# Embedding lookup, pairwise dot interactions and a three-layer MLP

A Trainium2 kernel in raw Bass, and a series of changes to it. Each change is traced through the code, then its result is given.

For 512 samples the kernel looks up 27 embedding rows: GpSimd gathers 20 of them by indirect DMA into a six-deep ring `raw`, and the tensor engine picks the other 7 by multiplying a one-hot matrix with a table split into `tab_hi` and `tab_lo`. The scalar engine brings the transposed gathers and the picked rows from PSUM into `emb`, whose 32 columns per sample are 27 features and 5 of zero padding. The `dots` matmuls form all pairwise products for groups of 32 samples, the scalar and vector engines copy them to `dots`, and three matmul layers per 128 samples end in `y_sb`. The scalar, vector and tensor engines walk one list made by `plan()`, and each hand-over between engines or DMAs is a counted semaphore.

## The inputs

The reference program's inputs, by name, type and shape:

~~~text
dense_ctx: float32 [512, 16]
ids: int32 [512, 27]
tbl_0: float32 [1250, 128]
tbl_1: float32 [1250, 128]
tbl_2: float32 [1000, 128]
tbl_3: float32 [1000, 128]
tbl_4: float32 [125000, 128]
tbl_5: float32 [12500, 128]
tbl_6: float32 [1000, 128]
tbl_7: float32 [1000, 128]
tbl_8: float32 [1250, 128]
tbl_9: float32 [12500, 128]
tbl_10: float32 [1000, 128]
tbl_11: float32 [1000, 128]
tbl_12: float32 [12500, 128]
tbl_13: float32 [1250, 128]
tbl_14: float32 [12500, 128]
tbl_15: float32 [1000, 128]
tbl_16: float32 [12500, 128]
tbl_17: float32 [12500, 128]
tbl_18: float32 [1000, 128]
tbl_19: float32 [1250, 128]
tbl_20: float32 [1250, 128]
tbl_21: float32 [1000, 128]
tbl_22: float32 [12500, 128]
tbl_23: float32 [1250, 128]
tbl_24: float32 [12500, 128]
tbl_25: float32 [1000, 128]
tbl_26: float32 [1250, 128]
W_top1: float32 [367, 512]
b_top1: float32 [512]
W_top2: float32 [512, 256]
b_top2: float32 [256]
W_top3: float32 [256, 1]
~~~

## The kernel

This version passes the check below.

~~~python
import numpy as np
TABLE_ROWS = [1250, 1250, 1000, 1000, 125000, 12500, 1000, 1000, 1250, 12500, 1000, 1000, 12500, 1250,
              12500, 1000, 12500, 12500, 1000, 1250, 1250, 1000, 12500, 1250, 12500, 1000, 1250]
FEATURES = len(TABLE_ROWS)
BATCH, EMBED, DENSE, HID1, HID2 = 512, 128, 16, 512, 256
PICKED_ROWS = 1000
PICKED = [f for f, rows in enumerate(TABLE_ROWS) if rows == PICKED_ROWS][:7]
FETCHED = [f for f in range(FEATURES) if f not in PICKED]
SLOTS = FETCHED + PICKED
PICKS = len(PICKED)
QUAD = 32
GROUP = 32
GROUPS = BATCH // GROUP
PER_FETCH = 128 // GROUP
FETCHES = len(FETCHED) // PER_FETCH
TILE = 128
TILES = BATCH // TILE
GROUPS_PER_TILE = TILE // GROUP
SET = 4
SETS = GROUP // SET
STEPS = 7
PICK_K = 125
PICK_CHUNKS = PICKED_ROWS // PICK_K
CHUNKS1, CHUNKS2 = HID1 // 128, HID2 // 128
RAW_RING = 6
TABLE_RING = 2
def plan():
    order = []
    for n in range(PICKS):
        order.append(("pick", n))
        if n >= 1:
            order.append(("turn", n - 1))
    turned = PICKS - 1
    after = []
    for g in range(GROUPS):
        while turned < GROUPS and turned <= g + max(1, 6 - g // 2):
            order.append(("turn", turned))
            turned += 1
        order.append(("dots", g))
        if after:
            order.append(after.pop(0))
        if g % GROUPS_PER_TILE == GROUPS_PER_TILE - 1:
            t = g // GROUPS_PER_TILE
            after += [("layer1", t), ("layer2", t), ("layer3", t)]
    return order + after
def build(nc, table, fetch_ids, fetch_base, pick_ids, pick_tables, pick_rows, dense, w1, b1, w2, b2, w3, y):
    import concourse.bass as bass
    from concourse import mybir
    from contextlib import ExitStack
    F32, F32R, I32 = mybir.dt.float32, mybir.dt.float32r, mybir.dt.int32
    ALU, ACT = mybir.AluOpType, mybir.ActivationFunctionType
    ctx = ExitStack()
    with ctx:
        def sb(name, shape, dt=F32):
            return ctx.enter_context(nc.sbuf_tensor(name, shape, dt))
        def pb(name, shape):
            return ctx.enter_context(nc.psum_tensor(name, shape, F32))
        def sem(name):
            return ctx.enter_context(nc.semaphore(name))
        ids_sb = sb("ids_sb", [128, GROUPS * FETCHES], I32)
        base_sb = sb("base_sb", [128, GROUPS * FETCHES], I32)
        rows_sb = sb("rows_sb", [128, GROUPS * FETCHES], I32)
        raw = sb("raw", [128, RAW_RING, FETCHES, EMBED])
        pick_ids_sb = sb("pick_ids_sb", [128, PICKS, BATCH], I32)
        pick_rows_sb = sb("pick_rows_sb", [128, PICK_CHUNKS])
        tab = sb("tab", [128, TABLE_RING, PICK_CHUNKS * EMBED])
        tab_hi = sb("tab_hi", [128, TABLE_RING, PICK_CHUNKS * EMBED], F32R)
        tab_lo = sb("tab_lo", [128, TABLE_RING, PICK_CHUNKS * EMBED], F32R)
        onehot = sb("onehot", [128, PICK_CHUNKS, BATCH], F32R)
        emb = sb("emb", [128, BATCH, QUAD])
        dots = sb("dots", [128, STEPS, BATCH])
        w1_sb = sb("w1_sb", [128, STEPS, HID1])
        w2_sb = sb("w2_sb", [128, CHUNKS1, HID2])
        w3_sb = sb("w3_sb", [128, CHUNKS2])
        b1_sb = sb("b1_sb", [128, CHUNKS1])
        b2_sb = sb("b2_sb", [128, CHUNKS2])
        ident = sb("ident", [128, 128])
        h1 = sb("h1", [128, CHUNKS1, TILE])
        h2 = sb("h2", [128, CHUNKS2, TILE])
        y_sb = sb("y_sb", [1, BATCH])
        turn_ps = pb("turn_ps", [128, 2, 512])
        dots_ps = pb("dots_ps", [128, 4, 512])
        acc_ps = pb("acc_ps", [128, 2, 512])
        ids_in = sem("ids_in")
        rows_ready = sem("rows_ready")
        ident_ready = sem("ident_ready")
        raw_in = [sem(f"raw_in{r}") for r in range(RAW_RING)]
        pick_rows_in = sem("pick_rows_in")
        pick_ids_in = [sem(f"pick_ids_in{n}") for n in range(PICKS)]
        tab_in = [sem(f"tab_in{r}") for r in range(TABLE_RING)]
        hi_ready = sem("hi_ready")
        lo_ready = sem("lo_ready")
        onehot_ready = sem("onehot_ready")
        onehot_used = sem("onehot_used")
        pick_out = sem("pick_out")
        turned_a = sem("turned_a")
        turned_b = sem("turned_b")
        turn_out_a = sem("turn_out_a")
        turn_out_b = sem("turn_out_b")
        pad_zero = sem("pad_zero")
        dense_zero = sem("dense_zero")
        dense_in = sem("dense_in")
        w1_in = sem("w1_in")
        w23_in = sem("w23_in")
        dotted = sem("dotted")
        dots_out_act = sem("dots_out_act")
        dots_out_dve = sem("dots_out_dve")
        layer1_a = sem("layer1_a")
        layer1_b = sem("layer1_b")
        h1_a = sem("h1_a")
        h1_b = sem("h1_b")
        layer2_done = sem("layer2_done")
        h2_ready = sem("h2_ready")
        layer3_done = sem("layer3_done")
        y_ready = sem("y_ready")
        y_written = sem("y_written")
        FIRST_FETCHES = 3
        order = plan()
        COLS = SET * FEATURES
        def turn_out(engine_copy, g, bank):
            a, b = (0, FIRST_FETCHES) if bank == 0 else (FIRST_FETCHES, FETCHES)
            src = turn_ps[:, bank, 0:(b - a) * 128].rearrange("p (f s) -> p f s", s=GROUP)
            dst = emb[:, g * GROUP:(g + 1) * GROUP, PER_FETCH * a:PER_FETCH * b].rearrange("p s f -> p f s")
            return engine_copy(dst, src)
        def dots_out(engine_copy, g, s):
            half = 2 * (g % 2)
            for c in range(4):
                n = STEPS if c < 3 else FEATURES - 3 * STEPS
                src = dots_ps[QUAD * s:QUAD * (s + 1), half:half + 2, 0:4 * COLS].rearrange(
                    "p b (q x) -> p b q x", q=4)[:, :, :, FEATURES * s + STEPS * c:FEATURES * s + STEPS * c + n]
                dst = dots[QUAD * c:QUAD * (c + 1), 0:n, g * GROUP:(g + 1) * GROUP].rearrange(
                    "p t (b q s) -> p b q t s", b=2, q=4)[:, :, :, :, s]
                last = engine_copy(dst, src)
            return last
        block = ctx.enter_context(nc.Block())
        @block.sync
        def _(sp):
            sp.dma_start(ids_sb[:, :], fetch_ids).then_inc(ids_in, 16)
            sp.dma_start(base_sb[:, :], fetch_base).then_inc(ids_in, 16)
            sp.dma_start(pick_rows_sb[:, :], pick_rows).then_inc(pick_rows_in, 16)
            for n in range(PICKS):
                sp.dma_start(pick_ids_sb[:, n, :], pick_ids[n:n + 1, :].broadcast_to([128, BATCH])).then_inc(pick_ids_in[n], 16)
                if n >= TABLE_RING:
                    sp.wait_ge(lo_ready, n - TABLE_RING + 1)
                    sp.wait_ge(hi_ready, n - TABLE_RING + 1)
                rows = pick_tables[n].rearrange("(p c) d -> p (c d)", c=PICK_CHUNKS)
                sp.dma_start(tab[0:120, n % TABLE_RING, :], rows[0:120, :]).then_inc(tab_in[n % TABLE_RING], 16)
                sp.dma_start(tab[120:PICK_K, n % TABLE_RING, :], rows[120:PICK_K, :]).then_inc(tab_in[n % TABLE_RING], 16)
                if n == 2:
                    sp.dma_start(w1_sb[:, :, :], w1).then_inc(w1_in, 16)
            sp.dma_start(w2_sb[:, :, :], w2.rearrange("(c p) n -> p c n", p=128)).then_inc(w23_in, 16)
            sp.dma_start(w3_sb[:, :], w3).then_inc(w23_in, 16)
            sp.dma_start(b1_sb[:, :], b1).then_inc(w23_in, 16)
            sp.dma_start(b2_sb[:, :], b2).then_inc(w23_in, 16)
            sp.wait_ge(dense_zero, 1)
            sp.dma_start(dots[3 * QUAD:3 * QUAD + DENSE, STEPS - 1, :], dense).then_inc(dense_in, 16)
            sp.wait_ge(y_ready, TILES)
            sp.dma_start(y, y_sb[:, :]).then_inc(y_written, 16)
            sp.wait_ge(y_written, 16)
        @block.gpsimd
        def _(pool):
            nc.gpsimd.memset(ident[:, :], 0.0).then_inc(ident_ready, 1)
            pool.wait_ge(ident_ready, 1)
            nc.gpsimd.affine_select(out=ident[:, :], in_=ident[:, :], compare_op=ALU.not_equal, fill=1.0, base=0,
                                    pattern=[[-1, 128]], channel_multiplier=1).then_inc(ident_ready, 1)
            pool.wait_ge(rows_ready, 1)
            for g in range(GROUPS):
                if g >= RAW_RING:
                    pool.wait_ge(turned_b, g - RAW_RING + 1)
                for k in range(FETCHES):
                    at = g * FETCHES + k
                    pool.indirect_dma_start(raw[:, g % RAW_RING, k, :], None, table,
                                            bass.IndirectOffsetOnAxis(rows_sb[:, at:at + 1], 0)).then_inc(
                                                raw_in[g % RAW_RING], 16)
        @block.vector
        def _(dve):
            dve.wait_ge(ids_in, 32)
            nc.vector.tensor_tensor(rows_sb[:, :], ids_sb[:, :], base_sb[:, :], ALU.add).then_inc(rows_ready, 1)
            nc.vector.memset(dots[3 * QUAD:4 * QUAD, STEPS - 1, :], 0.0).then_inc(dense_zero, 1)
            dve.wait_ge(pick_rows_in, 16)
            for kind, n in order:
                if kind == "pick":
                    dve.wait_ge(pick_ids_in[n], 16)
                    for c in range(PICK_CHUNKS):
                        if n >= 1:
                            dve.wait_ge(onehot_used, (n - 1) * PICK_CHUNKS + c + 1)
                        nc.vector.tensor_scalar(onehot[0:PICK_K, c, :], pick_ids_sb[0:PICK_K, n, :],
                                                pick_rows_sb[0:PICK_K, c:c + 1], None, ALU.is_equal).then_inc(onehot_ready, 1)
                        if c == 0:
                            dve.wait_ge(hi_ready, n + 1)
                            dve.wait_ge(tab_in[n % TABLE_RING], 32 * (n // TABLE_RING + 1))
                            if n >= TABLE_RING:
                                dve.wait_ge(onehot_used, PICK_CHUNKS * (n - TABLE_RING + 1))
                            nc.vector.tensor_tensor(tab_lo[0:PICK_K, n % TABLE_RING, :], tab[0:PICK_K, n % TABLE_RING, :],
                                                    tab_hi[0:PICK_K, n % TABLE_RING, :].bitcast(F32), ALU.subtract).then_inc(lo_ready, 1)
                    if n == 1:
                        nc.vector.memset(emb[:, :, FEATURES:QUAD], 0.0).then_inc(pad_zero, 1)
                elif kind == "dots":
                    dve.wait_ge(dotted, n + 1)
                    dots_out(nc.vector.tensor_copy, n, 2)
                    dots_out(nc.vector.tensor_copy, n, 3).then_inc(dots_out_dve, 1)
                elif kind == "layer1":
                    if n == 0:
                        dve.wait_ge(w23_in, 64)
                    if n >= 1:
                        dve.wait_ge(layer2_done, n)
                    dve.wait_ge(layer1_b, n + 1)
                    for m in (2, 3):
                        last = nc.vector.tensor_scalar(h1[:, m, :], acc_ps[:, 1, 128 * (m - 2):128 * (m - 1)],
                                                       b1_sb[:, m:m + 1], 0.0, ALU.add, ALU.max)
                    last.then_inc(h1_b, 1)
        @block.scalar
        def _(act):
            for kind, n in order:
                if kind == "pick":
                    act.wait_ge(tab_in[n % TABLE_RING], 32 * (n // TABLE_RING + 1))
                    if n >= TABLE_RING:
                        act.wait_ge(onehot_used, PICK_CHUNKS * (n - TABLE_RING + 1))
                    nc.scalar.copy(tab_hi[0:PICK_K, n % TABLE_RING, :], tab[0:PICK_K, n % TABLE_RING, :]).then_inc(hi_ready, 1)
                    if n >= 1:
                        act.wait_ge(onehot_used, PICK_CHUNKS * n)
                        nc.scalar.copy(emb[:, :, len(FETCHED) + n - 1], acc_ps[:, (n - 1) % 2, :]).then_inc(pick_out, 1)
                elif kind == "turn":
                    act.wait_ge(turned_a, n + 1)
                    turn_out(nc.scalar.copy, n, 0).then_inc(turn_out_a, 1)
                    act.wait_ge(turned_b, n + 1)
                    turn_out(nc.scalar.copy, n, 1).then_inc(turn_out_b, 1)
                    if n == PICKS - 2:
                        act.wait_ge(onehot_used, PICK_CHUNKS * PICKS)
                        nc.scalar.copy(emb[:, :, FEATURES - 1], acc_ps[:, (PICKS - 1) % 2, :]).then_inc(pick_out, 1)
                elif kind == "dots":
                    act.wait_ge(dotted, n + 1)
                    dots_out(nc.scalar.copy, n, 0)
                    dots_out(nc.scalar.copy, n, 1).then_inc(dots_out_act, 1)
                elif kind == "layer1":
                    if n == 0:
                        act.wait_ge(w23_in, 64)
                    if n >= 1:
                        act.wait_ge(layer2_done, n)
                    act.wait_ge(layer1_a, n + 1)
                    for m in (0, 1):
                        last = nc.scalar.activation(h1[:, m, :], acc_ps[:, 0, 128 * m:128 * (m + 1)], ACT.Relu,
                                                    bias=b1_sb[:, m:m + 1])
                    last.then_inc(h1_a, 1)
                elif kind == "layer2":
                    if n >= 1:
                        act.wait_ge(layer3_done, n)
                    act.wait_ge(layer2_done, n + 1)
                    for m in range(CHUNKS2):
                        last = nc.scalar.activation(h2[:, m, :], acc_ps[:, 0, 128 * m:128 * (m + 1)], ACT.Relu,
                                                    bias=b2_sb[:, m:m + 1])
                    last.then_inc(h2_ready, 1)
                else:
                    act.wait_ge(layer3_done, n + 1)
                    nc.scalar.copy(y_sb[:, n * TILE:(n + 1) * TILE], acc_ps[0:1, 1, 0:TILE]).then_inc(y_ready, 1)
        @block.tensor
        def _(pe):
            for kind, n in order:
                if kind == "pick":
                    pe.wait_ge(hi_ready, n + 1)
                    pe.wait_ge(lo_ready, n + 1)
                    if n >= 2:
                        pe.wait_ge(pick_out, n - 1)
                    for c in range(PICK_CHUNKS):
                        pe.wait_ge(onehot_ready, n * PICK_CHUNKS + c + 1)
                        nc.tensor.matmul(acc_ps[:, n % 2, :], tab_hi[0:PICK_K, n % TABLE_RING, EMBED * c:EMBED * (c + 1)],
                                         onehot[0:PICK_K, c, :], start=c == 0, stop=False)
                        last = nc.tensor.matmul(acc_ps[:, n % 2, :], tab_lo[0:PICK_K, n % TABLE_RING, EMBED * c:EMBED * (c + 1)],
                                                onehot[0:PICK_K, c, :], start=False, stop=c == PICK_CHUNKS - 1)
                        last.then_inc(onehot_used, 1)
                elif kind == "turn":
                    if n == 0:
                        pe.wait_ge(ident_ready, 2)
                    pe.wait_ge(raw_in[n % RAW_RING], 16 * FETCHES * (n // RAW_RING + 1))
                    if n >= 1:
                        pe.wait_ge(turn_out_a, n)
                    for k in range(FETCHES):
                        if k == FIRST_FETCHES and n >= 1:
                            pe.wait_ge(turn_out_b, n)
                        bank, at = (0, k) if k < FIRST_FETCHES else (1, k - FIRST_FETCHES)
                        last = nc.tensor.transpose(turn_ps[:, bank, 128 * at:128 * (at + 1)], raw[:, n % RAW_RING, k, :], ident[:, :])
                        if k == FIRST_FETCHES - 1:
                            last.then_inc(turned_a, 1)
                    last.then_inc(turned_b, 1)
                elif kind == "dots":
                    if n == 0:
                        pe.wait_ge(pad_zero, 1)
                        pe.wait_ge(pick_out, PICKS)
                    pe.wait_ge(turn_out_a, n + 1)
                    pe.wait_ge(turn_out_b, n + 1)
                    if n >= 2:
                        pe.wait_ge(dots_out_act, n - 1)
                        pe.wait_ge(dots_out_dve, n - 1)
                    for q in range(SETS):
                        at = n * GROUP + SET * q
                        bank = 2 * (n % 2) + q // 4
                        last = nc.tensor.matmul(dots_ps[:, bank, COLS * (q % 4):COLS * (q % 4 + 1)],
                                                emb[:, at:at + SET, :].rearrange("p s f -> p (s f)"),
                                                emb[:, at:at + SET, 0:FEATURES], start=True, stop=True)
                    last.then_inc(dotted, 1)
                elif kind == "layer1":
                    done = GROUPS_PER_TILE * (n + 1)
                    pe.wait_ge(dots_out_act, done)
                    pe.wait_ge(dots_out_dve, done)
                    if n == 0:
                        pe.wait_ge(w1_in, 16)
                        pe.wait_ge(dense_in, 16)
                    if n >= 1:
                        pe.wait_ge(h2_ready, n)
                        pe.wait_ge(y_ready, n)
                    for m in range(CHUNKS1):
                        for t in range(STEPS):
                            last = nc.tensor.matmul(acc_ps[:, m // 2, 128 * (m % 2):128 * (m % 2 + 1)],
                                                    w1_sb[:, t, 128 * m:128 * (m + 1)], dots[:, t, n * TILE:(n + 1) * TILE],
                                                    start=t == 0, stop=t == STEPS - 1)
                        if m == 1:
                            last.then_inc(layer1_a, 1)
                    last.then_inc(layer1_b, 1)
                elif kind == "layer2":
                    pe.wait_ge(h1_a, n + 1)
                    pe.wait_ge(h1_b, n + 1)
                    if n == 0:
                        pe.wait_ge(w23_in, 64)
                    for m in range(CHUNKS2):
                        for k in range(CHUNKS1):
                            last = nc.tensor.matmul(acc_ps[:, 0, 128 * m:128 * (m + 1)], w2_sb[:, k, 128 * m:128 * (m + 1)],
                                                    h1[:, k, :], start=k == 0, stop=k == CHUNKS1 - 1)
                    last.then_inc(layer2_done, 1)
                else:
                    pe.wait_ge(h2_ready, n + 1)
                    for k in range(CHUNKS2):
                        last = nc.tensor.matmul(acc_ps[0:1, 1, 0:TILE], w3_sb[:, k:k + 1], h2[:, k, :],
                                                start=k == 0, stop=k == CHUNKS2 - 1)
                    last.then_inc(layer3_done, 1)
def kernel(**inputs):
    import concourse.bacc as bacc
    from concourse import mybir
    from concourse.bass_utils import run_bass_kernel_spmd
    tables = [np.ascontiguousarray(inputs[f"tbl_{f}"]) for f in range(FEATURES)]
    ids = np.ascontiguousarray(inputs["ids"])
    fetch_ids = ids[:, FETCHED].reshape(GROUPS, GROUP, FETCHES, PER_FETCH).transpose(3, 1, 0, 2).reshape(128, -1)
    starts = np.concatenate([[0], np.cumsum([TABLE_ROWS[f] for f in FETCHED])[:-1]]).astype(np.int32)
    base = np.broadcast_to(starts.reshape(1, 1, FETCHES, PER_FETCH), (GROUPS, GROUP, FETCHES, PER_FETCH))
    pick_rows = np.arange(PICK_K * PICK_CHUNKS, dtype=np.float32).reshape(PICK_K, PICK_CHUNKS)
    pick_rows = np.concatenate([pick_rows, np.zeros((128 - PICK_K, PICK_CHUNKS), np.float32)])
    W1 = np.ascontiguousarray(inputs["W_top1"])
    w1 = np.zeros((4, QUAD, STEPS, HID1), W1.dtype)
    for j in range(1, FEATURES):
        for i in range(j):
            lo, hi = sorted((SLOTS[i], SLOTS[j]))
            w1[j // STEPS, i, j % STEPS] = W1[hi * (hi - 1) // 2 + lo]
    w1[3, 0:DENSE, STEPS - 1] = W1[FEATURES * (FEATURES - 1) // 2:]
    arrays = {
        "table": np.concatenate([tables[f] for f in FETCHED]),
        "fetch_ids": fetch_ids,
        "fetch_base": base.transpose(3, 1, 0, 2).reshape(128, -1),
        "pick_ids": ids[:, PICKED].T,
        **{f"pick_table{n}": tables[f] for n, f in enumerate(PICKED)},
        "pick_rows": pick_rows,
        "dense": inputs["dense_ctx"].T,
        "w1": w1.reshape(128, STEPS, HID1),
        "b1": inputs["b_top1"].reshape(CHUNKS1, 128).T,
        "w2": inputs["W_top2"],
        "b2": inputs["b_top2"].reshape(CHUNKS2, 128).T,
        "w3": inputs["W_top3"].reshape(CHUNKS2, 128).T,
    }
    arrays = {k: np.ascontiguousarray(a) for k, a in arrays.items()}
    nc = bacc.Bacc("TRN2", target_bir_lowering=False, num_devices=1)
    ap = {k: nc.dram_tensor(f"in_{k}", a.shape, mybir.dt.from_np(a.dtype), kind="ExternalInput").ap() for k, a in arrays.items()}
    y = nc.dram_tensor("out_y", (1, BATCH), mybir.dt.float32, kind="ExternalOutput").ap()
    build(nc, ap["table"], ap["fetch_ids"], ap["fetch_base"], ap["pick_ids"], [ap[f"pick_table{n}"] for n in range(PICKS)],
          ap["pick_rows"], ap["dense"], ap["w1"], ap["b1"], ap["w2"], ap["b2"], ap["w3"], y)
    r = run_bass_kernel_spmd(nc, [{f"in_{k}": a for k, a in arrays.items()}], core_ids=[0])
    return r.results[0]["out_y"].reshape(BATCH, 1)
~~~

## The check

Each version is built for the chip and then run in the instruction-level simulator with its race detector on. The run must end, and the outputs must be finite and agree with the reference within bounds. A version can fail by a data race (a PSUM bank conflict among them), a semaphore race, a deadlock, NaN or inf, wrong values, a read of memory that it has not written, or a refusal by the build. The simulator fills memory that was never written with NaN and refuses most reads of bytes that still belong to an earlier tile.

## Change 1, to the kernel above

~~~diff
--- before.py
+++ after.py
@@ -211,12 +211,17 @@
                     last.then_inc(h1_b, 1)
         @block.scalar
         def _(act):
+            def high_half(n):
+                act.wait_ge(tab_in[n % TABLE_RING], 32 * (n // TABLE_RING + 1))
+                if n >= TABLE_RING:
+                    act.wait_ge(onehot_used, PICK_CHUNKS * (n - TABLE_RING + 1))
+                nc.scalar.copy(tab_hi[0:PICK_K, n % TABLE_RING, :], tab[0:PICK_K, n % TABLE_RING, :]).then_inc(hi_ready, 1)
             for kind, n in order:
                 if kind == "pick":
-                    act.wait_ge(tab_in[n % TABLE_RING], 32 * (n // TABLE_RING + 1))
-                    if n >= TABLE_RING:
-                        act.wait_ge(onehot_used, PICK_CHUNKS * (n - TABLE_RING + 1))
-                    nc.scalar.copy(tab_hi[0:PICK_K, n % TABLE_RING, :], tab[0:PICK_K, n % TABLE_RING, :]).then_inc(hi_ready, 1)
+                    if n == 0:
+                        high_half(0)
+                    if n + 1 < PICKS:
+                        high_half(n + 1)
                     if n >= 1:
                         act.wait_ge(onehot_used, PICK_CHUNKS * n)
                         nc.scalar.copy(emb[:, :, len(FETCHED) + n - 1], acc_ps[:, (n - 1) % 2, :]).then_inc(pick_out, 1)
~~~

The scalar engine's table rounding moves into `high_half`, called for pick 0 up front and then for pick `n + 1` ahead of the evacuation of pick `n - 1`. Two things are to be checked: whether every wait in `high_half(n + 1)` can be met before that evacuation raises `pick_out`, and whether the `tab_hi` slot it overwrites has no reader left on the tensor or vector engine.

For n ≥ 1, `high_half(n + 1)` waits for `onehot_used` at 8n, the same count as `act.wait_ge(onehot_used, PICK_CHUNKS * n)` below it. The tensor engine reaches 8n at the end of pick n - 1, which needs `hi_ready` and `lo_ready` at n and, from its third pick on, `pick_out` at n - 2. On entering pick n the scalar engine has already raised `hi_ready` to n + 1 and `pick_out` to n - 1. The `tab_in` wait needs table n + 1, which `sp` loads once `lo_ready` and `hi_ready` are at n. Neither wait needs the evacuation that follows.

With two slots, `high_half(n + 1)` overwrites the one that held pick n - 1. Each `onehot_used` increment sits on the `tab_lo` matmul behind its chunk's `tab_hi` matmul, and the Trainium skill, "TensorE: Matmul & The Clock Gate", says matmuls complete in program order, so 8n covers all eight `tab_hi` reads. Pick n - 1 itself began behind `lo_ready` at n, raised by the vector subtract that reads the slot. No reader remains.

Verdict: it passes the check.

Result: the version passed the check.

## Change 2, to the kernel above

~~~diff
--- before.py
+++ after.py
@@ -23,7 +23,7 @@
 PICK_CHUNKS = PICKED_ROWS // PICK_K
 CHUNKS1, CHUNKS2 = HID1 // 128, HID2 // 128
 RAW_RING = 6
-TABLE_RING = 2
+TABLE_RING = 3
 def plan():
     order = []
     for n in range(PICKS):
@@ -163,6 +163,7 @@
             pool.wait_ge(ident_ready, 1)
             nc.gpsimd.affine_select(out=ident[:, :], in_=ident[:, :], compare_op=ALU.not_equal, fill=1.0, base=0,
                                     pattern=[[-1, 128]], channel_multiplier=1).then_inc(ident_ready, 1)
+            nc.gpsimd.memset(emb[:, :, FEATURES:QUAD], 0.0).then_inc(pad_zero, 1)
             pool.wait_ge(rows_ready, 1)
             for g in range(GROUPS):
                 if g >= RAW_RING:
@@ -193,8 +194,6 @@
                                 dve.wait_ge(onehot_used, PICK_CHUNKS * (n - TABLE_RING + 1))
                             nc.vector.tensor_tensor(tab_lo[0:PICK_K, n % TABLE_RING, :], tab[0:PICK_K, n % TABLE_RING, :],
                                                     tab_hi[0:PICK_K, n % TABLE_RING, :].bitcast(F32), ALU.subtract).then_inc(lo_ready, 1)
-                    if n == 1:
-                        nc.vector.memset(emb[:, :, FEATURES:QUAD], 0.0).then_inc(pad_zero, 1)
                 elif kind == "dots":
                     dve.wait_ge(dotted, n + 1)
                     dots_out(nc.vector.tensor_copy, n, 2)
~~~

`TABLE_RING` grows from 2 to 3, and the zeroing of the padding columns of `emb` moves from the vector engine to GpSimd, before the gathers. Two things are to be checked: whether each reuse of a slot of `tab`, `tab_hi` and `tab_lo` follows its last reader at the new depth, and whether `pad_zero` orders the single memset before the first `dots` matmul.

At depth 3, slot `n % TABLE_RING` last held pick n - 3. Before loading table n, `sp` waits for `lo_ready` and `hi_ready` at n - 2, so both readers of `tab`, the scalar copy and the vector subtract, have finished picks 0 to n - 3. The scalar and vector engines wait for `onehot_used` at 8(n - 2) before rewriting `tab_hi` and `tab_lo`, which counts all eight chunks of pick n - 3. That pick started behind `lo_ready` at n - 2, so the subtract's read of `tab_hi` is over too. Each use of a slot adds two DMAs of 16, matching `32 * (n // TABLE_RING + 1)`.

The padding is columns 27 to 31. The scalar engine writes columns 0 to 19 from the turns and 20 to 26 from the picks, so the GpSimd memset is the padding's only writer. It alone increments `pad_zero`, and it follows only GpSimd's own `ident_ready` wait. The Trainium skill, "GPSIMD Engine Reference", counts a write complete when the data has landed in SBUF, so `pe.wait_ge(pad_zero, 1)` puts the zeros before the first `dots` matmul.

Verdict: it passes the check.

Result: the version passed the check.

## Change 3, on top of change 1

~~~diff
--- before.py
+++ after.py
@@ -23,7 +23,7 @@
 PICK_CHUNKS = PICKED_ROWS // PICK_K
 CHUNKS1, CHUNKS2 = HID1 // 128, HID2 // 128
 RAW_RING = 6
-TABLE_RING = 2
+TABLE_RING = 3
 def plan():
     order = []
     for n in range(PICKS):
@@ -163,6 +163,7 @@
             pool.wait_ge(ident_ready, 1)
             nc.gpsimd.affine_select(out=ident[:, :], in_=ident[:, :], compare_op=ALU.not_equal, fill=1.0, base=0,
                                     pattern=[[-1, 128]], channel_multiplier=1).then_inc(ident_ready, 1)
+            nc.gpsimd.memset(emb[:, :, FEATURES:QUAD], 0.0).then_inc(pad_zero, 1)
             pool.wait_ge(rows_ready, 1)
             for g in range(GROUPS):
                 if g >= RAW_RING:
@@ -193,8 +194,6 @@
                                 dve.wait_ge(onehot_used, PICK_CHUNKS * (n - TABLE_RING + 1))
                             nc.vector.tensor_tensor(tab_lo[0:PICK_K, n % TABLE_RING, :], tab[0:PICK_K, n % TABLE_RING, :],
                                                     tab_hi[0:PICK_K, n % TABLE_RING, :].bitcast(F32), ALU.subtract).then_inc(lo_ready, 1)
-                    if n == 1:
-                        nc.vector.memset(emb[:, :, FEATURES:QUAD], 0.0).then_inc(pad_zero, 1)
                 elif kind == "dots":
                     dve.wait_ge(dotted, n + 1)
                     dots_out(nc.vector.tensor_copy, n, 2)
~~~

`TABLE_RING` grows to 3 beneath the one-pick-ahead `high_half`, and the memset of the padding columns of `emb` moves from the vector engine to GpSimd. Two things are to be checked: whether `high_half(n + 1)` writes its `tab_hi` slot only after the pick three earlier has been consumed, and whether the `dots` matmuls read the padding only after the GpSimd memset that raises `pad_zero`.

With `TABLE_RING` at 3, `high_half(n + 1)` writes slot (n + 1) % 3, which last held pick n - 2. From n = 2 on, its wait evaluates to `onehot_used` at 8(n - 1), the eight chunks of each of picks 0 to n - 2. The increment is on each chunk's `tab_lo` matmul, behind the `tab_hi` matmul, and matmuls complete in program order. The other reader, the vector subtract of pick n - 2, raised `lo_ready` to n - 1 before the tensor engine could begin that pick. The source is fresh as well: `sp` reloads the `tab` slot only with `lo_ready` and `hi_ready` at n - 1, and the copy waits for that load's 32 on `tab_in`. The slot is free when written.

`pad_zero` now has one source, the GpSimd memset of `emb[:, :, FEATURES:QUAD]`, five columns that neither the turns (0 to 19) nor the pick copies (20 to 26) touch. It stands ahead of `pool.wait_ge(rows_ready, 1)` and needs nothing from another engine. The tensor engine passes `pe.wait_ge(pad_zero, 1)` at `dots` 0, so every matmul that reads 32 columns finds the zeros written.

Verdict: it passes the check.

Result: the version passed the check.

## Change 4, to the kernel above

~~~diff
--- before.py
+++ after.py
@@ -163,6 +163,7 @@
             pool.wait_ge(ident_ready, 1)
             nc.gpsimd.affine_select(out=ident[:, :], in_=ident[:, :], compare_op=ALU.not_equal, fill=1.0, base=0,
                                     pattern=[[-1, 128]], channel_multiplier=1).then_inc(ident_ready, 1)
+            nc.gpsimd.memset(emb[:, :, FEATURES:QUAD], 0.0).then_inc(pad_zero, 1)
             pool.wait_ge(rows_ready, 1)
             for g in range(GROUPS):
                 if g >= RAW_RING:
~~~

GpSimd gains a memset of the padding columns of `emb` that increments `pad_zero`, and the vector engine's memset of those columns, with its own increment, stays. Two things are to be checked: whether the two engines' writes to `emb[:, :, FEATURES:QUAD]` are ordered against each other, and whether `pe.wait_ge(pad_zero, 1)` implies that every write to the padding is complete before the first `dots` matmul.

Two instructions write `emb[:, :, FEATURES:QUAD]`. GpSimd does it after `affine_select`, behind only its own `ident_ready` wait; the vector engine does it at the end of pick 1. Up to there the vector engine has waited on `ids_in`, `pick_rows_in`, `pick_ids_in`, `tab_in`, `hi_ready` and `onehot_used`. The first four are raised by DMAs that `sp` issues. `hi_ready` at 2 comes from scalar copies that waited on `tab_in`, and `onehot_used` up to 8 from pick 0 on the tensor engine, which waited on `hi_ready`, `lo_ready` and `onehot_ready`. No link in that chain starts at the GpSimd memset, and GpSimd waits on no vector increment before it. The two writes of the same five columns are unordered: a write-write race at the vector memset.

`pad_zero` now collects two increments, and `pe.wait_ge(pad_zero, 1)` accepts either, so that wait does not cover both fills. It stands at `dots` 0, behind all seven picks, so the write conflict after pick 1 is met first. Both fills store 0.0, so a chip would hold the same bytes; it is the check's race rule that is broken.

Verdict: it fails with a data race.

Result: the version failed with a data race.

~~~text
RaceCondition: Single-core race (core 0)
WRITE(emb) without proper synchronization with prior op WRITE(emb) which is Pool instruction #8, but this WRITE is only synchronized with Pool instructions through #4.
Prior Instruction I-103 :  PL Memset out=[dt.float32@emb_set+27:[[16384, 128], [32, 512], [1, 5]]] mode=Const constant=0  update:S[pad_zero]++1
Current Instruction I-393 : DVE Memset out=[dt.float32@emb_set+27:[[16384, 128], [32, 512], [1, 5]]] mode=Const constant=0  update:S[pad_zero]++1
~~~

## Change 5, on top of change 3

~~~diff
--- before.py
+++ after.py
@@ -194,6 +194,8 @@
                                 dve.wait_ge(onehot_used, PICK_CHUNKS * (n - TABLE_RING + 1))
                             nc.vector.tensor_tensor(tab_lo[0:PICK_K, n % TABLE_RING, :], tab[0:PICK_K, n % TABLE_RING, :],
                                                     tab_hi[0:PICK_K, n % TABLE_RING, :].bitcast(F32), ALU.subtract).then_inc(lo_ready, 1)
+                    if n == 1:
+                        nc.vector.memset(emb[:, :, FEATURES:QUAD], 0.0).then_inc(pad_zero, 1)
                 elif kind == "dots":
                     dve.wait_ge(dotted, n + 1)
                     dots_out(nc.vector.tensor_copy, n, 2)
~~~

The vector engine again zeroes the padding columns of `emb` after pick 1 and increments `pad_zero`, beside the GpSimd memset already there. Two things are to be checked: whether `pe.wait_ge(pad_zero, 1)` covers every write to the padding that the `dots` matmuls read, and whether some semaphore orders the GpSimd and vector writes to `emb[:, :, FEATURES:QUAD]`.

`pad_zero` is now raised once by the GpSimd memset and once by the vector memset, two increments in all. `pe.wait_ge(pad_zero, 1)` passes on the first of them, whichever engine it comes from, so it does not show the other fill to be complete. That line is at `dots` 0, after all seven picks, and an earlier conflict stands in front of it.

The vector engine reaches its memset at the end of pick 1. Its waits before that are `ids_in`, `pick_rows_in`, `pick_ids_in` and `tab_in`, all from DMAs of `sp`; `hi_ready` at 2, from `high_half(0)` and `high_half(1)`, which waited only on `tab_in`; and `onehot_used` up to 8, from the tensor engine's pick 0, which waited on `hi_ready`, `lo_ready` and `onehot_ready`. GpSimd raises none of these. In the other direction, the GpSimd memset precedes `pool.wait_ge(rows_ready, 1)`, so it follows no vector instruction either. Two unordered writes meet on columns 27 to 31 of `emb`, a data race at the vector memset. Both write 0.0, so a chip's bytes would not differ; the check's ordering rule is what fails.

Verdict: it fails with a data race.

Result: the version failed with a data race.

~~~text
RaceCondition: Single-core race (core 0)
WRITE(emb) without proper synchronization with prior op WRITE(emb) which is Pool instruction #8, but this WRITE is only synchronized with Pool instructions through #4.
Prior Instruction I-101 :  PL Memset out=[dt.float32@emb_set+27:[[16384, 128], [32, 512], [1, 5]]] mode=Const constant=0  update:S[pad_zero]++1
Current Instruction I-391 : DVE Memset out=[dt.float32@emb_set+27:[[16384, 128], [32, 512], [1, 5]]] mode=Const constant=0  update:S[pad_zero]++1
~~~
